# A change to a kernel

A Trainium2 kernel in raw Bass. Each change is traced through the code before it is run; then its result is given, and at the end why.

## The inputs

From the reference program:

~~~python
kernel_name = 'mk_gps_d2_gnn_r16_f355c3'
~~~

The reference program's inputs, by name, type and shape:

~~~text
x: float32 [625, 768]
src: int32 [10000]
dst: int32 [10000]
edge_type_3: int32 [10000]
node_type_3: int32 [625]
L0_gnn_node_emb: float32 [3, 128]
L0_gnn_w_rel1: float32 [3, 896, 896]
L0_gnn_w_root1: float32 [896, 896]
L0_gnn_b1: float32 [896]
L0_gnn_w_rel2: float32 [3, 896, 768]
L0_gnn_w_root2: float32 [896, 768]
L0_gnn_b2: float32 [768]
L0_gnn_w_rel3: float32 [3, 768, 768]
L0_gnn_w_root3: float32 [768, 768]
L0_gnn_b3: float32 [768]
L0_mix_W_qkv: float32 [768, 2304]
L0_mix_b_qkv: float32 [2304]
L0_mix_W_proj: float32 [768, 768]
L0_mix_b_proj: float32 [768]
L0_mix_random_features: float32 [256, 64]
L0_ffn_w_fc: float32 [192, 768]
L0_ffn_b_fc: float32 [192]
L0_ffn_w_proj: float32 [768, 192]
L0_ffn_b_proj: float32 [768]
L0_ffn_alpha_e: float32 [3]
L0_ffn_alpha_r: float32 [3]
L1_gnn_W: float32 [768, 768]
L1_gnn_b: float32 [768]
L1_mix_W_qkv: float32 [768, 2304]
L1_mix_W_proj: float32 [768, 768]
L1_mix_b_proj: float32 [768]
L1_mix_gamma: float32 [768]
L1_mix_beta: float32 [768]
L1_mix_random_features: float32 [256, 64]
L1_ffn_Wg_s: float32 [1, 768, 1536]
L1_ffn_Wu_s: float32 [1, 768, 1536]
L1_ffn_Wd_s: float32 [1, 1536, 768]
L1_ffn_Wg_r: float32 [8, 768, 1536]
L1_ffn_Wu_r: float32 [8, 768, 1536]
L1_ffn_Wd_r: float32 [8, 1536, 768]
L1_ffn_W_router: float32 [768, 8]
L1_ffn_expert_bias: float32 [8]
~~~

## The kernel

This version passes the check below. Parts that the changes do not touch are left out, as marked.

~~~python
from contextlib import ExitStack
import numpy as np
import concourse.bass as bass
from concourse import mybir
F32 = mybir.dt.float32
F32R = mybir.dt.float32r
BF16 = mybir.dt.bfloat16
F16 = mybir.dt.float16
I32 = mybir.dt.int32
U32 = mybir.dt.uint32
ALU = mybir.AluOpType
ACT = mybir.ActivationFunctionType
AX = mybir.AxisListType
P = 128
NODES = 625
TT = (NODES + P - 1) // P
TS = [min(P, NODES - P * t) for t in range(TT)]
ROWS = [(t, 0, P) for t in range(TT - 1)] + [(TT - 1, 0, 112), (TT - 1, 112, TS[TT - 1])]
HN = 314
NT = 2 * HN
D = 768
KD = D // P
# ... lines 23 to 28 left out
RELS = 3
# ... lines 30 to 39 left out
WE_MIX, WE_GNN, WE_MOE = KD * 256, K1 * 256, KD * 384
RING_SLOTS = 2
# ... lines 42 to 46 left out
        self.raw = k.sb("ring_raw", [P, RING_SLOTS, WE_GNN], F32)
        self.hi = k.sb("ring_hi", [P, RING_SLOTS, WE_GNN], F32R)
        self.lo = k.sb("ring_lo", [P, RING_SLOTS, WE_GNN], F32R)
        self.loaded = [k.lasting_sem(f"ring_loaded{i}") for i in range(RING_SLOTS)]
# ... lines 51 to 55 left out
class Stream:
    def __init__(self, ring, chunks):
        self.ring, self.chunks, self.base = ring, chunks, len(ring.parts)
        ring.parts += [len(parts) for _, _, parts in chunks]
        self.freed = {}
        self.next = None
    def split(self, n):
        return self.ring.lo_done, self.base + n + 1
    def views(self, n):
        kt, cols, _ = self.chunks[n]
        slot = (self.base + n) % RING_SLOTS
        return [b[:, slot, 0:kt * cols].rearrange("p (k c) -> p k c", c=cols) for b in (self.ring.hi, self.ring.lo)]
def load_chunk(sp, st, n):
    g, ring = st.base + n, st.ring
    kt, cols, parts = st.chunks[n]
    if g >= RING_SLOTS:
        sp.wait_ge(ring.lo_done, g - RING_SLOTS + 1)
    dst = ring.raw[:, g % RING_SLOTS, 0:kt * cols].rearrange("p (k c) -> p k c", c=cols)
    for c0, c1, src in parts:
        sp.dma_start(dst[:, :, c0:c1], src).then_inc(ring.loaded[g % RING_SLOTS], 16)
def split_chunk(pool, st, n):
    g, ring = st.base + n, st.ring
    size = st.chunks[n][0] * st.chunks[n][1]
    raw, hi, lo = [b[:, g % RING_SLOTS, 0:size] for b in (ring.raw, ring.hi, ring.lo)]
# ... lines 80 to 86 left out
def stream_loads(sp, st):
    for n in range(RING_SLOTS, len(st.chunks)):
        load_chunk(sp, st, n)
    if st.next:
        preload(sp, st.next)
# ... lines 92 to 97 left out
    g, ring = st.base + n, st.ring
# ... lines 99 to 101 left out
def ring_low(dve, st, n):
    if n == len(st.chunks):
        return ring_low(dve, st.next, 0)
    g, ring = st.base + n, st.ring
    size = st.chunks[n][0] * st.chunks[n][1]
    raw, hi, lo = [b[:, g % RING_SLOTS, 0:size] for b in (ring.raw, ring.hi, ring.lo)]
    dve.wait_ge(ring.hi_done, g + 1)
    dve.tensor_tensor(lo, raw, hi.bitcast(F32), ALU.subtract).then_inc(ring.lo_done, 1)
# ... lines 110 to 112 left out
V_CHUNK = (0, 1, 3)
# ... lines 114 to 122 left out
def square_chunks(w):
    return [one_chunk(w, 256, c * 256) for c in range(D // 256)]
# ... lines 125 to 130 left out
def split_product(pe, out, lhs, rhs, first, last):
    for i, (a, b) in enumerate(((0, 0), (0, 1), (1, 0))):
        mm = pe.matmul(out, lhs[a], rhs[b], start=(first and i == 0), stop=(last and i == 2))
    return mm
# ... lines 135 to 142 left out
def feature_major(t):
    return t[:].rearrange("p t d -> p (t d)")[:, 0:KD * NT].rearrange("p (j n) -> p j n", n=NT)
# ... lines 145 to 154 left out
    ts = TS[t]
    for j in range(KD):
        bank = k.banks[2 * (t % 2) + j // 4]
        mm = pe.transpose(bank[:, (j % 4) * P:(j % 4) * P + ts], src[0:ts, j * P:(j + 1) * P], k.ident[0:ts, 0:ts])
# ... lines 159 to 162 left out
        src = k.banks[2 * (t % 2) + b][:, 0:(j1 - j0) * P].rearrange("p (j n) -> p j n", n=P)[:, :, 0:TS[t]]
# ... lines 164 to 167 left out
        src = k.banks[2 * (t % 2) + b][:, 0:(j1 - j0) * P].rearrange("p (j n) -> p j n", n=P)[:, :, 0:TS[t]]
        ins = dve.tensor_tensor(dst[:, j0:j1, 1, t * P:t * P + TS[t]], src,
                                dst[:, j0:j1, 0, t * P:t * P + TS[t]].bitcast(F32), ALU.subtract)
    ins.then_inc(lo_done, 1)
def norm_stats(dve, link, k, src, mean_var):
    for t in range(TT):
        ts = TS[t]
        for h in range(2):
            ins = dve.bn_stats(k.bn[0:ts, t, h, :], src[0:ts, t, h * 384:(h + 1) * 384])
        link(ins)
        dve.bn_aggr(mean_var[0:ts, t, :], k.bn[0:ts, t, :, :].rearrange("p h s -> p (h s)"))
# ... lines 179 to 185 left out
        block = ctx.enter_context(k.nc.Block())
        @block.gpsimd
        def _(pool):
            k.clear_last(pool)
# ... lines 190 to 204 left out
        def _(act):
            act.wait_ge(s["var_ready"], 1)
            act.activation(k.root[:], k.ve[:], ACT.Sqrt).then_inc(s["root_ready"], 1)
            for t in range(TT):
                to_feature_major_act(act, k, k.xt, t, s["turned"], s["hi_done"])
        @block.tensor
        def _(pe):
            for t in range(TT):
                pe.wait_ge(s["xn_ready"], t + 1)
                if t >= 2:
                    pe.wait_ge(s["lo_done"], t - 1)
                turn_tile(pe, k, xn[:, t % slots, :], t).then_inc(s["turned"], 1)
def rsqrt_of_var(dve, link, k, s):
    link(dve.tensor_copy(k.ve[:, 0:1], k.mv[:, 0, 1:2]))
    link(dve.tensor_scalar(k.ve[:], k.mv[:, :, 1], EPS, None, ALU.add))
    rsqrt_of_ve(dve, link, k, s)
def rsqrt_of_ve(dve, link, k, s):
    dve.tensor_copy(k.tmp5[:], k.ve[:]).then_inc(s["var_ready"], 1)
    dve.wait_ge(s["root_ready"], 1)
    link(dve.reciprocal(k.rstd[:], k.root[:]))
    link(dve.tensor_tensor(k.tmp5[:], k.rstd[:], k.rstd[:], ALU.mult))
    link(dve.tensor_tensor(k.tmp5[:], k.tmp5[:], k.ve[:], ALU.mult))
    link(dve.tensor_scalar(k.tmp5[:], k.tmp5[:], -0.5, 1.5, ALU.mult, ALU.add))
    link(dve.tensor_tensor(k.rstd[:], k.rstd[:], k.tmp5[:], ALU.mult))
def phase_attend(k, name, second, b_qkv, rf):
    FUNC = ACT.Exp if second else ACT.Relu
    KV_SCALE = 1.0 / MF if second else 1.0 / (DH * MF)
    with ExitStack() as ctx:
        k.begin(ctx)
        st = k.streams[name]
# ... lines 235 to 242 left out
        at_f = feature_major(k.a)
# ... lines 244 to 255 left out
            k.x_dram = k.nc.dram_tensor("x_dram", (NODES, D), F32).ap()
# ... lines 257 to 266 left out
        block = ctx.enter_context(k.nc.Block())
# ... lines 268 to 284 left out
        def _(sp):
            if second:
                for t, r0, r1 in ROWS:
                    sp.dma_start(k.x_dram[t * P + r0:t * P + r1, :], k.x[r0:r1, t, :]).then_inc(s["saved"], 16)
            stream_loads(sp, st)
# ... lines 290 to 423 left out
        def _(act):
# ... lines 425 to 479 left out
            for p in range(PAIRS):
# ... lines 481 to 519 left out
                if second:
                    if p >= 1:
                        act.wait_ge(s["at_out"], p)
                    for n, hd in enumerate((1, 0)):
                        act.wait_ge(s["at_mm"], 2 * p + n + 1)
                        act.activation(halves(den[own(hd), :]), num_pair(hd)[other(hd), :, 0:HN], ACT.Identity,
                                       bias=tiny[other(hd), 0:1]).then_inc(s["den_f"], 1)
# ... lines 527 to 534 left out
        def _(dve):
# ... lines 536 to 598 left out
            for p in range(PAIRS):
# ... lines 600 to 631 left out
                dve.tensor_tensor(kv[:, 1, :, :], kvf[:], kv[:, 0, :, :].bitcast(F32), ALU.subtract).then_inc(s["kv_lo"], 1)
                if p + 1 < PAIRS:
                    qk_low(p + 1, QUERIES)
                if second:
                    for n, hd in enumerate((1, 0)):
                        dve.wait_ge(s["at_mm"], 2 * p + n + 1)
                        dve.tensor_copy(halves(at_f[own(hd), p, :]), num_pair(hd)[own(hd), :, 0:HN]).then_inc(s["num_f"], 1)
                    dve.wait_ge(s["den_f"], 2 * p + 2)
                    link(dve.reciprocal(den, den))
                    dve.wait_ge(s["num_f"], 2 * p + 2)
                    dve.tensor_tensor(at_f[:, p, :], at_f[:, p, :], den, ALU.mult).then_inc(s["at_out"], 1)
                if p + 6 <= len(st.chunks):
# ... lines 644 to 679 stand in the diff
            k.clear_last(pool)
        @block.tensor
        def _(pe):
            for c in range(3):
                pe.wait_ge(*st.split(c))
                wh = st.views(c)
                for t in range(TT):
                    i = c * TT + t
                    if i >= 2:
                        pe.wait_ge(s["proj_out"], i - 1)
                    for j in range(KD):
                        if i == 0:
                            pe.wait_ge(s["t_lo"], j + 1)
                        mm = split_product(pe, k.banks[4 + i % 2][0:TS[t], 0:256],
# ... lines 694 to 700 stand in the diff
                            for u in range(TT):
                                for h in range(2):
                                    pe.matmul(k.pair[0][:, h, 0:HN], k.ones[:], k.C[:, r, u, h * HN:(h + 1) * HN],
                                              start=(r == 0 and u == 0), stop=(r == RELS - 1 and u == TT - 1))
                        pe.wait_ge(s["over_made"], 1)
                        pe.matmul(k.banks[7][:, 0:2], k.ones[:], over[:], start=True, stop=True).then_inc(s["check_mm"], 1)
# ... lines 707 to 744 stand in the diff
            def upper_digits(t):
                dve.wait_ge(s["quot"], t + 1)
                if t >= 2:
                    dve.wait_ge(s["quot2"], t - 1)
                dve.tensor_scalar(upper[:, t % 2, :], quot[:, t % 2, :], TO_INT, -TO_INT, ALU.add, ALU.add)\
                    .then_inc(s["upper"], 1)
            def digits(t):
                up = upper[:, t % 2, :]
                dve.wait_ge(s["upper"], t + 1)
                dve.scalar_tensor_tensor(k.C[:, 0, t, :], up, -float(BASE), raw[:, t, :], ALU.mult, ALU.add)\
                    .then_inc(s["low"], 1)
                dve.wait_ge(s["quot2"], t + 1)
                dve.tensor_scalar(k.C[:, 2, t, :], quot2[:, t % 2, :], TO_INT, -TO_INT, ALU.add, ALU.add)\
                    .then_inc(s["top_digit"], 1)
                dve.wait_ge(s["top_digit"], t + 1)
# ... lines 760 to 762 left out
            def decode(step):
                if step % 2 == 0:
                    upper_digits(step // 2)
                else:
                    digits(step // 2)
            def largest():
                dve.wait_ge(s["decoded"], TT)
                link(dve.tensor_reduce(checks[:, TT:TT + 1], checks[:, 0:TT], AX.X, ALU.max))
                dve.tensor_scalar(over[:], checks[:, TT:TT + 1].broadcast_to([P, 2]), float(BASE), None, ALU.is_ge)\
                    .then_inc(s["over_made"], 1)
            def steps_to_take():
# ... lines 774 to 778 left out
                link(dve.tensor_tensor(c, a, b, ALU.add))
                link(dve.tensor_scalar(d, c, 0.5, None, ALU.is_gt))
                dve.tensor_scalar(k.steps[:], d, float(STEPS - 1), 1.0, ALU.mult, ALU.add)
                dve.tensor_scalar(k.slots[:, 0:1], d, -float(RELS), float(RELS), ALU.mult, ALU.add)
# ... lines 783 to 836 stand in the diff
TO_INT = 1.5 * 2 ** 23
def count_pieces():
    pieces, seen = [], set()
    for s in range(TT):
# ... lines 841 to 854 left out
def phase_start(k, src, dst, edge_type):
    flat = k.psum[:].rearrange("p b n -> p (b n)")
    with ExitStack() as ctx:
# ... lines 858 to 866 left out
        raw = k.sb("n0_raw", [P, TT * NT], F32)
# ... lines 868 to 870 left out
        block = ctx.enter_context(k.nc.Block())
# ... lines 872 to 895 left out
        def _(dve):
# ... lines 897 to 904 left out
            def low(i):
                t, j0, j1 = X_TURNS[i]
                dve.wait_ge(s["hi_done"], i + 1)
                at = slice(t * P, t * P + TS[t])
# ... lines 909 to 928 left out
            for t in range(TT):
                ts = TS[t]
# ... lines 931 to 993 left out
            "loaded", "iota_made", "chain", "hot", "tile_mm", "added", "recounted",
            "emb_loaded", "own_made", "emb_made", "emb_ready", "emb_hi"))
        block = ctx.enter_context(k.nc.Block())
# ... lines 997 to 1000 left out
        def _(sp):
            for i, e in enumerate((src, dst, edge_type)):
                sp.dma_start(edges_i[:, i, :], e.rearrange("(p j) -> p j", p=EP)).then_inc(s["loaded"], 16)
            sp.dma_start(emb_sb[:], node_emb).then_inc(s["emb_loaded"], 16)
            for r in range(RELS):
                sp.dma_start(type_i[r:r + 1, :], node_type.rearrange("(a n) -> a n", a=1)).then_inc(s["emb_loaded"], 16)
        @block.gpsimd
        def _(pool):
            k.clear_last(pool)
            pool.iota(iota_i[:], [[1, SW]], base=0, channel_multiplier=0).then_inc(s["iota_made"], 1)
            pool.iota(own[:], [[0, 1]], base=0, channel_multiplier=1,
                      allow_small_or_imprecise_dtypes=True).then_inc(s["own_made"], 1)
# ... lines 1013 to 1055 left out
        def _(act):
            act.wait_ge(s["emb_ready"], 1)
            act.activation(halves(k.et[:, 0, 0, :]), k.pair[3][:, :, 0:HN], ACT.Copy).then_inc(s["emb_hi"], 1)
# ... lines 1059 to 1075 left out
def phase_rgcn(k, name, h_in, h_out, d_in, d_out, bias, layer):
    kt, mt = d_in // P, d_out // P
    cuts = column_cuts(d_out)
    with ExitStack() as ctx:
        k.begin(ctx)
        st = k.streams[name]
        y = k.sb(f"{name}_y", [P, 2, TT, 2, 256], F32R)
        room = k.a[:].rearrange("p t d -> p (t d)")
        acc = room[:, RELS * NT:(RELS + 2) * NT].rearrange("p (m n) -> p m n", m=2)
        part = room[:, (RELS + 2) * NT:(RELS + 3) * NT]
# ... lines 1086 to 1104 left out
        block = ctx.enter_context(k.nc.Block())
        @block.sync
        def _(sp):
            sp.dma_start(b[:], bias.rearrange("(m p) -> p m", p=P), allow_slow_non_contiguous=True).then_inc(s["small"], 16)
            stream_loads(sp, st)
# ... lines 1110 to 1124 left out
        def _(pe):
# ... lines 1126 to 1136 left out
            for kind, c, r in jobs:
# ... lines 1138 to 1153 left out
                for m in range(w // P):
# ... lines 1155 to 1169 left out
                    else:
                        pe.wait_ge(*st.split(4 * c + 3))
                        wh = st.views(4 * c + 3)
# ... lines 1173 to 1258 left out
        block = ctx.enter_context(k.nc.Block())
        @block.gpsimd
        def _(pool):
            k.clear_last(pool)
# ... lines 1263 to 1289 left out
def gnn_block(k, I):
    with ExitStack() as ctx:
        k.enter(ctx)
        k.gnn = k.sb("gnn_sb", [P, (RELS * TT + 2 * K1) * NT], F32R)
        k.C_or_spare = k.gnn[:, 0:(RELS + 1) * TT * NT].rearrange("p (r t n) -> p r t n", t=TT, n=NT)
        k.C = k.C_or_spare[:, 0:RELS]
        k.ones = k.sb("ones_r", [P, P], F32R)
        k.steps = k.sb("count_steps", [P, 1], I32)
# ... lines 1298 to 1304 stand in the diff
        hb = k.gnn[:, RELS * TT * NT:].rearrange("p (j a n) -> p j a n", j=K1, a=2)
        first = lambda j: k.xt[:, j, :, :] if j < KD else k.et[:, 0, :, :]
        second = lambda j: hb[:, j, :, :]
        phase_rgcn(k, "g1", first, second, D1, D1, I["L0_gnn_b1"], 0)
        phase_rgcn(k, "g2", second, first, D1, D, I["L0_gnn_b2"], 1)
# ... lines 1310 to 1315 left out
def phase_ffn(k, name, w_fc, b_fc, w_proj, b_proj, alpha_e, alpha_r):
    with ExitStack() as ctx:
# ... lines 1318 to 1328 left out
        bp = k.sb(f"{name}_bp", [P, D], F32)
# ... lines 1330 to 1336 left out
        block = ctx.enter_context(k.nc.Block())
        @block.gpsimd
        def _(pool):
            k.clear_last(pool)
# ... lines 1341 to 1343 left out
        def _(sp):
            sp.dma_start(al[:, 0:3], alpha_e.partition_broadcast(P)).then_inc(s["loaded"], 16)
            sp.dma_start(al[:, 3:6], alpha_r.partition_broadcast(P)).then_inc(s["loaded"], 16)
            sp.dma_start(fc[:], w_fc.rearrange("(g p) d -> p g d", p=HP)).then_inc(s["loaded"], 16)
            sp.dma_start(pr[:], w_proj.rearrange("(k p) h -> p k h", p=P)).then_inc(s["loaded"], 16)
            sp.dma_start(bf[:], b_fc.rearrange("(g p) -> p g", p=HP), allow_slow_non_contiguous=True).then_inc(s["loaded"], 16)
            sp.dma_start(bp[:], b_proj.partition_broadcast(P)).then_inc(s["loaded"], 16)
        @block.vector
        def _(dve):
# ... lines 1353 to 1394 left out
            for i in range(2 * TT):
                t, c = divmod(i, 2)
                x = k.x[0:TS[t], t, c * 384:(c + 1) * 384]
                dve.wait_ge(s["o_mm"], i + 1)
                dve.tensor_tensor(x, k.banks[4 + i % 2][0:TS[t], 0:384], x, ALU.add).then_inc(s["o_read"], 1)
        @block.scalar
        def _(act):
            act.wait_ge(s["w_f"], 1)
            act.activation(w0[:, 0, :, :], w0f[:], ACT.Copy).then_inc(s["w_hi"], 1)
            act.activation(w1[:, 0, :, :], w1f[:], ACT.Copy).then_inc(s["w_hi"], 1)
            for g in range(2):
                act.wait_ge(s["g_in"], g + 1)
                act.activation(g2[:, g, :], g1[:, g, :], ACT.Tanh, scale=GELU_C).then_inc(s["g_tanh"], 1)
            for g in range(2):
                act.wait_ge(s["h_f"], g + 1)
                act.activation(h[:, g, 0, :], hf[:, g, :], ACT.Copy).then_inc(s["h_hi"], 1)
        @block.tensor
        def _(pe):
# ... lines 1413 to 1429 left out
            for i in range(2 * TT):
                t, c = divmod(i, 2)
                if i >= 2:
                    pe.wait_ge(s["o_read"], i - 1)
                for g in range(2):
                    mm = split_product(pe, k.banks[4 + i % 2][0:TS[t], 0:384],
# ... lines 1436 to 1552 stand in the diff
FEWEST_JOBS = (2 * NODES + BLK - 1) // BLK
SPARE = TT * P
TABLES = 4
def phase_router(k, name, w_router, bias, shared_src):
    with ExitStack() as ctx:
# ... lines 1558 to 1564 left out
        at_f = k.sb(f"{name}_at_f", [P, TT, 8], F32)
# ... lines 1566 to 1579 left out
        ones = k.sb(f"{name}_ones", [P, P], BF16)
# ... lines 1581 to 1583 left out
        before = k.sb(f"{name}_before", [P, EXPERTS + 1], F32)
        prod = k.sb(f"{name}_prod", [P, TT, 2, EXPERTS], F32)
        at = k.sb(f"{name}_at", [P, TT, 2], F32)
# ... lines 1587 to 1597 left out
        block = ctx.enter_context(k.nc.Block())
        @block.sync
        def _(sp):
            sp.dma_start(wf[:], weight_view(w_router)).then_inc(s["loaded"], 16)
            sp.dma_start(b[:], bias.partition_broadcast(P)).then_inc(s["loaded"], 16)
            for i in range(RAW):
                load_shared(sp, k, shared_src, i, i)
            for t, r0, r1 in ROWS:
                sp.dma_start(k.xn_dram[t * P + r0:t * P + r1, :], k.a[r0:r1, t, :]).then_inc(s["kept"], 16)
            sp.wait_ge(s["kept"], 16 * len(ROWS))
# ... lines 1608 to 1618 left out
        def _(act):
            act.wait_ge(s["loaded"], 32)
            act.activation(w[:, 0, :, :], wf[:], ACT.Copy).then_inc(s["w_hi"], 1)
            act.wait_ge(s["gap_made"], 1)
            act.activation(ex[:], gap[:], ACT.Exp).then_inc(s["ex_made"], 1)
            act.wait_ge(s["wt_made"], 1)
            act.activation(wt_hl[:, 0, :, :], wt[:], ACT.Copy).then_inc(s["wt_hi"], 1)
        @block.tensor
        def _(pe):
# ... lines 1628 to 1645 left out
            for i in range(2 * TT):
                ts = TS[i // 2]
# ... lines 1648 to 1651 left out
        def _(dve):
# ... lines 1653 to 1664 left out
            for t in range(TT):
                ts = TS[t]
# ... lines 1667 to 1741 left out
RAW = 3
# ... lines 1743 to 1756 left out
        raw = k.moe_raw[:, 0:RAW * WE_MOE].rearrange("p (s n) -> p s n", s=RAW)
# ... lines 1758 to 1765 left out
        loaded = k.moe_loaded
        block = ctx.enter_context(k.nc.Block())
# ... lines 1768 to 1806 left out
            def views(half, i):
                spl = (half * CH + i) % SPL
                return [w[:, spl, :].rearrange("p (k c) -> p k c", c=GC) for w in (whi, wlo)]
# ... lines 1810 to 1905 left out
                    dve.tensor_tensor(x, out_bank(half, i)[0:ts, 0:GC], x, ALU.add).then_inc(s["o_read"], 1)
            run(dve, unit)
CH_COLS = 512
CH_ELEMS = KD // 2 * CH_COLS
HCH = F_MOE // CH_COLS
DC = D // 2
# ... lines 1912 to 1916 left out
RAWS = 9
SHARED_RAWS = 6
HIGH_LEAD = 6
LOW_LEAD = 5
LOADED_BY = (0, 1, 3, 2, 4, 5)
# ... lines 1922 to 1929 left out
        c, part = divmod(i, 4)
# ... lines 1931 to 1933 left out
    src = routed_chunk(weights, i)
    dst = k.moe_raw[:, i * CH_ELEMS:(i + 1) * CH_ELEMS].rearrange("p (k c) -> p k c", k=src.shape[1])
    sp.dma_start(dst, src).then_inc(k.moe_loaded[LOADED_BY[i]], 16)
def phase_routed_experts(k, name, routed, out):
    with ExitStack() as ctx:
        k.begin(ctx)
        more = k.sb(f"{name}_more", [P, (RAWS - SHARED_RAWS) * CH_ELEMS], F32)
        raw = [(k.moe_raw if r < SHARED_RAWS else more)[:, q * CH_ELEMS:(q + 1) * CH_ELEMS]
               for r, q in ((r, r % SHARED_RAWS) for r in range(RAWS))]
# ... lines 1943 to 1960 left out
        loaded = [k.moe_loaded[i] for i in LOADED_BY] + [k.sem(f"{name}_loaded{r}") for r in range(SHARED_RAWS, RAWS)]
        block = ctx.enter_context(k.nc.Block())
# ... lines 1963 to 2132 left out
        def _(pe):
# ... lines 2134 to 2145 left out
            def widen(j, i):
                wait_low(pe, j, i)
                c, part = divmod(i, 4)
# ... lines 2149 to 2158 left out
            def narrow(j, i):
# ... lines 2160 to 2164 left out
                for half in range(2):
                    cols = slice(half * DC, (half + 1) * DC)
# ... lines 2167 to 2224 left out
    def sb(self, name, shape, dt):
        return self.inner.enter_context(self.nc.sbuf_tensor(name, shape, dt))
# ... lines 2227 to 2236 left out
def build(nc, I, out):
    with ExitStack() as ctx:
# ... lines 2239 to 2242 left out
        k.banks = [psum[:, b, :] for b in range(8)]
# ... lines 2244 to 2246 left out
        k.xt = k.sb("xt_sb", [P, KD, 2, NT], F32R)
        k.ident = k.sb("ident", [P, P], F32)
        k.one = k.sb("one", [P, 1], F32)
        k.bn = k.sb("bn", [P, TT, 2, 6], F32)
        k.mv = k.sb("mv", [P, TT, 2], F32)
        k.ve = k.sb("ve", [P, TT], F32)
        k.root = k.sb("root", [P, TT], F32)
        k.rstd = k.sb("rstd", [P, TT], F32)
# ... lines 2255 to 2257 left out
        ring = Ring(k)
        k.streams = {
            "m0": Stream(ring, attend_chunks(I["L0_mix_W_qkv"])),
            "p0": Stream(ring, square_chunks(I["L0_mix_W_proj"])),
            "g1": Stream(ring, rgcn_chunks(I["L0_gnn_w_rel1"], I["L0_gnn_w_root1"])),
# ... lines 2263 to 2270 stand in the diff
            st.next = after
        k.raw_dram = nc.dram_tensor("count_raw_dram", (P, TT * NT), F32).ap()
        k.raw_saved = k.lasting_sem("raw_saved")
        k.summed = k.lasting_sem("counts_summed")
        phase_start(k, I["src"], I["dst"], I["edge_type_3"])
        phase_attend(k, "m0", False, I["L0_mix_b_qkv"], I["L0_mix_random_features"])
        gnn_block(k, I)
        phase_norm(k, "n1")
        phase_ffn(k, "f0", I["L0_ffn_w_fc"], I["L0_ffn_b_fc"], I["L0_ffn_w_proj"], I["L0_ffn_b_proj"],
# ... lines 2280 to 2287 stand in the diff
def kernel(**inputs):
    import numpy as _np
    import concourse.bacc as _bacc
    from concourse import mybir as _mybir
# ... lines 2292 to 2302 left out
~~~

## The check

Each version is built for the chip and then run in the instruction-level simulator with its race detector on. The run must end, and the outputs must be finite and agree with the reference within bounds. A version can fail by a data race, a semaphore race, a deadlock, NaN or inf, wrong values, a read of memory that it has not written, or a refusal by the build. The simulator fills memory that was never written with NaN and refuses most reads of bytes that still belong to an earlier tile.

## Change 1, to the kernel above

~~~diff
--- before.py
+++ after.py
@@ -644,36 +644,29 @@
                     ring_low(dve, st, p + 6)
 CHECK_AT = 12
 INVERSE_AT = (0, 1, 2, 3, 6, 7)
-def phase_project(k, name, second, b_proj, x_src, gamma=None, beta=None):
+def phase_project(k, name, b_proj, x_src):
     with ExitStack() as ctx:
         k.begin(ctx)
         st = k.streams[name]
-        at = k.sb(f"{name}_at", [P, KD, 2, NT], F32R) if second else \
-            k.gnn[:, RELS * TT * NT:(RELS * TT + 2 * KD) * NT].rearrange("p (j a n) -> p j a n", j=KD, a=2)
+        at = k.gnn[:, RELS * TT * NT:(RELS * TT + 2 * KD) * NT].rearrange("p (j a n) -> p j a n", j=KD, a=2)
         bp = k.sb(f"{name}_bp", [P, D], F32)
         at_f = feature_major(k.a)
-        if second:
-            gb = k.sb(f"{name}_gb", [P, 2, D], F32)
-            y_sb = k.sb(f"{name}_y", [P, TT, D], F32)
-        else:
-            raw = k.sb("count_raw", [P, TT, NT], F32)
-            quot = k.sb("digit_quot", [P, 2, NT], F32)
-            upper = k.sb("digit_upper", [P, 2, NT], F32)
-            quot2 = k.sb("digit_quot2", [P, 2, NT], F32)
-            shift = k.sb("digit_shift", [P, 1], F32)
-            over = k.sb("count_over", [P, 2], F32R)
-            checks = k.sb("count_checks", [P, TT + 5], F32)
+        raw = k.sb("count_raw", [P, TT, NT], F32)
+        quot = k.sb("digit_quot", [P, 2, NT], F32)
+        upper = k.sb("digit_upper", [P, 2, NT], F32)
+        quot2 = k.sb("digit_quot2", [P, 2, NT], F32)
+        shift = k.sb("digit_shift", [P, 1], F32)
+        over = k.sb("count_over", [P, 2], F32R)
+        checks = k.sb("count_checks", [P, TT + 5], F32)
         s = signals(k, name, (
-            "small", "x_loaded", "chain", "t_hi", "t_lo", "proj_mm", "proj_out", "var_ready", "root_ready", "raw_loaded", "ones_f", "ones_r",
+            "small", "x_loaded", "chain", "t_hi", "t_lo", "proj_mm", "proj_out", "raw_loaded", "ones_f", "ones_r",
             "shift_made", "quot", "upper", "quot2", "low", "top_digit", "decoded", "over_made", "check_mm"))
         st.freed.update({c: (s["proj_mm"], TT * (c + 1)) for c in range(3)})
-        smalls = 3 if second else 1
         block = ctx.enter_context(k.nc.Block())
         @block.sync
         def _(sp):
-            if not second:
-                sp.wait_ge(k.raw_saved, 16)
-                sp.dma_start(raw[:].rearrange("p t n -> p (t n)"), k.raw_dram).then_inc(s["raw_loaded"], 16)
+            sp.wait_ge(k.raw_saved, 16)
+            sp.dma_start(raw[:].rearrange("p t n -> p (t n)"), k.raw_dram).then_inc(s["raw_loaded"], 16)
             stream_loads(sp, st)
         @block.gpsimd
         def _(pool):
@@ -694,7 +687,7 @@
                                            [at[:, j, a, t * P:t * P + TS[t]] for a in range(2)],
                                            [w[:, j, :] for w in wh], j == 0, j == KD - 1)
                     mm.then_inc(s["proj_mm"], 1)
-                    if not second and i == CHECK_AT:
+                    if i == CHECK_AT:
                         pe.wait_ge(s["ones_r"], 1)
                         pe.wait_ge(s["decoded"], TT)
                         for r in range(RELS):
@@ -707,38 +700,29 @@
         @block.scalar
         def _(act):
             act.dma_start(bp[:], b_proj.partition_broadcast(P)).then_inc(s["small"], 16)
-            if second:
-                act.dma_start(gb[:, 0, :], gamma.partition_broadcast(P)).then_inc(s["small"], 16)
-                act.dma_start(gb[:, 1, :], beta.partition_broadcast(P)).then_inc(s["small"], 16)
             for t, r0, r1 in ROWS:
                 act.dma_start(k.x[r0:r1, t, :], x_src[t * P + r0:t * P + r1, :]).then_inc(s["x_loaded"], 16)
             for t in range(KD):
                 act.activation(at[:, t, 0, :], at_f[:, t, :], ACT.Copy).then_inc(s["t_hi"], 1)
             ring_high(act, st, 1)
-            if not second:
-                act.wait_ge(s["ones_f"], 1)
-                act.activation(k.ones[:], quot[:, 0, 0:P], ACT.Copy).then_inc(s["ones_r"], 1)
-                act.wait_ge(s["shift_made"], 1)
-                act.wait_ge(s["ones_r"], 1)
-                act.wait_ge(s["raw_loaded"], 16)
-                for t in range(TT):
-                    if t >= 2:
-                        act.wait_ge(s["upper"], t - 1)
-                    act.activation(quot[:, t % 2, :], raw[:, t, :], ACT.Identity, bias=shift[:, 0:1],
-                                   scale=1.0 / BASE).then_inc(s["quot"], 1)
-                    act.wait_ge(s["upper"], t + 1)
-                    if t >= 2:
-                        act.wait_ge(s["top_digit"], t - 1)
-                    act.activation(quot2[:, t % 2, :], upper[:, t % 2, :], ACT.Identity, bias=shift[:, 0:1],
-                                   scale=1.0 / BASE).then_inc(s["quot2"], 1)
-                    if t == 2:
-                        ring_high(act, st, 2)
-                ring_high(act, st, 3)
-            if second:
-                ring_high(act, st, 2)
-                ring_high(act, st, 3)
-                act.wait_ge(s["var_ready"], 1)
-                act.activation(k.root[:], k.ve[:], ACT.Sqrt).then_inc(s["root_ready"], 1)
+            act.wait_ge(s["ones_f"], 1)
+            act.activation(k.ones[:], quot[:, 0, 0:P], ACT.Copy).then_inc(s["ones_r"], 1)
+            act.wait_ge(s["shift_made"], 1)
+            act.wait_ge(s["ones_r"], 1)
+            act.wait_ge(s["raw_loaded"], 16)
+            for t in range(TT):
+                if t >= 2:
+                    act.wait_ge(s["upper"], t - 1)
+                act.activation(quot[:, t % 2, :], raw[:, t, :], ACT.Identity, bias=shift[:, 0:1],
+                               scale=1.0 / BASE).then_inc(s["quot"], 1)
+                act.wait_ge(s["upper"], t + 1)
+                if t >= 2:
+                    act.wait_ge(s["top_digit"], t - 1)
+                act.activation(quot2[:, t % 2, :], upper[:, t % 2, :], ACT.Identity, bias=shift[:, 0:1],
+                               scale=1.0 / BASE).then_inc(s["quot2"], 1)
+                if t == 2:
+                    ring_high(act, st, 2)
+            ring_high(act, st, 3)
         @block.vector
         def _(dve):
             link = Link(dve, s["chain"])
@@ -783,54 +767,30 @@
                 dve.memset(k.slots[:, 1:STEPS // RELS], 0)
                 for r in range(1, RELS):
                     dve.memset(k.slots[:, r * (STEPS // RELS):(r + 1) * (STEPS // RELS)], r)
-            if not second:
-                dve.memset(quot[:, 0, 0:P], 1.0).then_inc(s["ones_f"], 1)
-                dve.memset(shift[:], -(BASE / 2 - 1) / BASE).then_inc(s["shift_made"], 1)
+            dve.memset(quot[:, 0, 0:P], 1.0).then_inc(s["ones_f"], 1)
+            dve.memset(shift[:], -(BASE / 2 - 1) / BASE).then_inc(s["shift_made"], 1)
             for j in range(KD):
                 dve.wait_ge(s["t_hi"], j + 1)
                 dve.tensor_tensor(at[:, j, 1, :], at_f[:, j, :], at[:, j, 0, :].bitcast(F32), ALU.subtract)\
                     .then_inc(s["t_lo"], 1)
             ring_low(dve, st, 1)
-            dve.wait_ge(s["small"], 16 * smalls)
+            dve.wait_ge(s["small"], 16)
             dve.wait_ge(s["x_loaded"], 16 * len(ROWS))
-            y_all = y_sb if second else k.x
-            if second:
-                for t in range(TT):
-                    ins = dve.tensor_scalar(y_sb[0:TS[t], t, :], k.x[0:TS[t], t, :], k.mv[0:TS[t], t, 0:1],
-                                            k.rstd[0:TS[t], t:t + 1], ALU.subtract, ALU.mult)
-                link(ins)
             for t in range(TT):
-                ins = dve.tensor_tensor(y_all[0:TS[t], t, :], y_all[0:TS[t], t, :], bp[0:TS[t], :], ALU.add)
+                ins = dve.tensor_tensor(k.x[0:TS[t], t, :], k.x[0:TS[t], t, :], bp[0:TS[t], :], ALU.add)
             link(ins)
             for i in range(3 * TT):
                 c, t = i // TT, i % TT
-                y = y_all[0:TS[t], t, c * 256:(c + 1) * 256]
+                y = k.x[0:TS[t], t, c * 256:(c + 1) * 256]
                 dve.wait_ge(s["proj_mm"], i + 1)
                 dve.tensor_tensor(y, k.banks[4 + i % 2][0:TS[t], 0:256], y, ALU.add).then_inc(s["proj_out"], 1)
-                if not second:
-                    if i < 2 * TT:
-                        decode(i)
-                    if i == 2 * TT - 1:
-                        largest()
+                if i < 2 * TT:
+                    decode(i)
+                if i == 2 * TT - 1:
+                    largest()
                 if i in (TT, 2 * TT):
                     ring_low(dve, st, 1 + i // TT)
-            if not second:
-                steps_to_take()
-            if second:
-                dve.wait_ge(s["proj_out"], 3 * TT)
-                norm_stats(dve, link, k, y_sb, k.mv)
-                rsqrt_of_var(dve, link, k, s)
-                for op in range(4):
-                    for t in range(TT):
-                        ts = TS[t]
-                        y = y_sb[0:ts, t, :]
-                        if op == 0:
-                            ins = dve.tensor_scalar(y, y, k.mv[0:ts, t, 0:1], k.rstd[0:ts, t:t + 1], ALU.subtract, ALU.mult)
-                        elif op == 3:
-                            ins = dve.tensor_tensor(k.x[0:ts, t, :], k.x[0:ts, t, :], y, ALU.add)
-                        else:
-                            ins = dve.tensor_tensor(y, y, gb[0:ts, op - 1, :], ALU.mult if op == 1 else ALU.add)
-                    link(ins)
+            steps_to_take()
 UNROLL = 16
 SW = TT * P
 BASE = 256
@@ -1298,7 +1258,7 @@
         k.slots = k.sb("count_slots", [P, STEPS], I32)
         k.inv = k.a[:].rearrange("p t d -> p (t d)")[:, 0:RELS * NT].rearrange("p (r n) -> p r n", r=RELS)
         k.total_dram = k.nc.dram_tensor("count_total_dram", (P, TT * NT), F32).ap()
-        phase_project(k, "p0", False, I["L0_mix_b_proj"], I["x"])
+        phase_project(k, "p0", I["L0_mix_b_proj"], I["x"])
         k.enter(ctx)
         k.et = k.sb("et_sb", [P, 1, 2, NT], F32R)
         phase_recount(k, I["src"], I["dst"], I["edge_type_3"], I["L0_gnn_node_emb"], I["node_type_3"])
@@ -1436,117 +1396,220 @@
                                        [h[:, g, a, t * P:t * P + TS[t]] for a in range(2)],
                                        [w1[:, a, g, c * 384:(c + 1) * 384] for a in range(2)], g == 0, g == 1)
                 mm.then_inc(s["o_mm"], 1)
-def phase_gcn(k, name, bias):
+DEGREES_AT = 8
+LOOPS_AT = 6
+ROOT_AT = TT + 1
+def phase_mix_out(k, name, b_proj, gamma, beta, x_src, bias):
+    UNITS = 3 * TT
+    BANKS = 6
     with ExitStack() as ctx:
         k.begin(ctx)
         st = k.streams[name]
-        total = k.sb(f"{name}_total", [P, TT, NT], F32)
+        room = k.sb(f"{name}_room", [P, 2 * TT * D], F32R)
+        at = room[:, 0:KD * 2 * NT].rearrange("p (j a n) -> p j a n", j=KD, a=2)
+        y = room[:].rearrange("p (t a d) -> p t a d", t=TT, a=2)
+        at_f = feature_major(k.a)
+        total = k.a[:].rearrange("p t d -> p (t d)")[:, 0:TT * NT].rearrange("p (t n) -> p t n", n=NT)
         adj = k.sb(f"{name}_adj", [P, TT, NT], F32R)
+        y_sb = k.sb(f"{name}_y", [P, TT, D], F32)
+        rows = k.sb(f"{name}_rows", [P, 4, D], F32)
+        bp, gm, bt, bg = [rows[:, i, :] for i in range(4)]
         ones = k.sb(f"{name}_ones", [P, 2], F32)
-        y = k.sb(f"{name}_y", [P, TT, 2, D], F32R)
-        yf = k.sb(f"{name}_yf", [P, 2, 256], F32)
-        bp = k.sb(f"{name}_bp", [P, D], F32)
+        shift = k.sb(f"{name}_shift", [P, TT], F32)
+        deg = k.sb(f"{name}_deg", [P, TT], F32)
+        deg_root = k.sb(f"{name}_deg_root", [P, TT], F32)
+        deg_tmp = k.sb(f"{name}_deg_tmp", [P, TT], F32)
+        dinv = k.sb(f"{name}_dinv", [P, TT], F32)
         s = signals(k, name, (
-            "loaded", "chain", "ones_made", "deg_mm", "var_ready", "root_ready", "looped", "adj_made", "y_mm", "y_f",
+            "rows_loaded", "x_loaded", "total_loaded", "chain", "shift_made", "t_hi", "t_lo", "xn_made", "u_mm", "proj_out",
+            "looped", "adj_made", "deg_mm", "deg_ready", "deg_root", "dinv_made", "var_ready", "root_ready", "normed",
             "y_hi", "y_lo", "o_mm", "o_read"))
-        st.freed.update({c: (s["y_mm"], TT * (c + 1)) for c in range(3)})
+        st.freed.update({n: (s["u_mm"], TT * (n + 1)) for n in range(6)})
         block = ctx.enter_context(k.nc.Block())
+        def unit_bank(u):
+            return k.banks[u % BANKS]
         @block.sync
         def _(sp):
-            sp.dma_start(total[:].rearrange("p t n -> p (t n)"), k.total_dram).then_inc(s["loaded"], 16)
-            sp.dma_start(bp[:], bias.partition_broadcast(P)).then_inc(s["loaded"], 16)
-            stream_loads(sp, st)
+            for t, r0, r1 in ROWS:
+                sp.dma_start(k.x[r0:r1, t, :], x_src[t * P + r0:t * P + r1, :]).then_inc(s["x_loaded"], 16)
+            for i, row in enumerate((b_proj, gamma, beta, bias)):
+                sp.dma_start(rows[:, i, :], row.partition_broadcast(P)).then_inc(s["rows_loaded"], 16)
+            load_chunk(sp, st, 2)
+            sp.wait_ge(s["t_lo"], KD)
+            sp.dma_start(total.rearrange("p t n -> p (t n)"), k.total_dram).then_inc(s["total_loaded"], 16)
+            for n in range(3, 6):
+                load_chunk(sp, st, n)
         @block.gpsimd
         def _(pool):
             k.clear_last(pool)
+        @block.tensor
+        def _(pe):
+            def bank_free(u):
+                v = u - BANKS
+                if v >= 2 * UNITS:
+                    pe.wait_ge(s["o_read"], v - 2 * UNITS + 1)
+                elif v >= UNITS:
+                    pe.wait_ge(s["y_lo"], v - UNITS + 1)
+                elif v >= 0:
+                    pe.wait_ge(s["proj_out"], v + 1)
+            for u in range(2 * UNITS):
+                n, t = divmod(u, TT)
+                if t == 0:
+                    pe.wait_ge(*st.split(n))
+                wh = st.views(n)
+                bank_free(u)
+                src = at if u < UNITS else k.xt
+                for j in range(KD):
+                    if u == 0:
+                        pe.wait_ge(s["t_lo"], j + 1)
+                    mm = split_product(pe, unit_bank(u)[0:TS[t], 0:256],
+                                       [src[:, j, a, t * P:t * P + TS[t]] for a in range(2)],
+                                       [w[:, j, :] for w in wh], j == 0, j == KD - 1)
+                mm.then_inc(s["u_mm"], 1)
+                if u == DEGREES_AT:
+                    pe.wait_ge(s["looped"], 1)
+                    for t in range(TT):
+                        for v in range(TT):
+                            mm = pe.matmul(k.banks[7][0:TS[t], 2 * t:2 * t + 2], total[0:TS[v], v, t * P:t * P + TS[t]],
+                                           ones[0:TS[v], :], start=(v == 0), stop=(v == TT - 1))
+                    mm.then_inc(s["deg_mm"], 1)
+            pe.wait_ge(s["adj_made"], 1)
+            pe.wait_ge(s["y_lo"], UNITS)
+            for i in range(2 * TT):
+                t, c = divmod(i, 2)
+                bank_free(2 * UNITS + i)
+                for v in range(TT):
+                    for a in range(2):
+                        mm = pe.matmul(unit_bank(2 * UNITS + i)[0:TS[t], 0:384], adj[0:TS[v], v, t * P:t * P + TS[t]],
+                                       y[0:TS[v], v, a, c * 384:(c + 1) * 384],
+                                       start=(v == 0 and a == 0), stop=(v == TT - 1 and a == 1))
+                mm.then_inc(s["o_mm"], 1)
+        @block.scalar
+        def _(act):
+            for j in range(KD):
+                act.activation(at[:, j, 0, :], at_f[:, j, :], ACT.Copy).then_inc(s["t_hi"], 1)
+            ring_high(act, st, 1)
+            act.wait_ge(s["shift_made"], 1)
+            act.wait_ge(s["x_loaded"], 16 * len(ROWS))
+            for t in range(TT):
+                act.activation(y_sb[0:TS[t], t, :], k.x[0:TS[t], t, :], ACT.Identity, bias=shift[0:TS[t], t:t + 1],
+                               scale=k.rstd[0:TS[t], t:t + 1]).then_inc(s["xn_made"], 1)
+            ring_high(act, st, 2)
+            act.wait_ge(s["looped"], 1)
+            act.activation(adj[:], total, ACT.Copy).then_inc(s["adj_made"], 1)
+            ring_high(act, st, 3)
+            act.wait_ge(s["deg_ready"], 1)
+            act.activation(deg_root[:], deg[:], ACT.Sqrt).then_inc(s["deg_root"], 1)
+            ring_high(act, st, 4)
+            act.wait_ge(s["dinv_made"], 1)
+            for i in range(UNITS):
+                c, t = divmod(i, TT)
+                act.wait_ge(s["u_mm"], UNITS + i + 1)
+                act.activation(y[0:TS[t], t, 0, c * 256:(c + 1) * 256], unit_bank(UNITS + i)[0:TS[t], 0:256], ACT.Copy,
+                               scale=dinv[0:TS[t], t:t + 1]).then_inc(s["y_hi"], 1)
+                if i == TT - 1:
+                    ring_high(act, st, 5)
+                if i == ROOT_AT:
+                    act.wait_ge(s["var_ready"], 1)
+                    act.activation(k.root[:], k.ve[:], ACT.Sqrt).then_inc(s["root_ready"], 1)
+                if ROOT_AT + 1 <= i < ROOT_AT + 1 + TT:
+                    t = i - ROOT_AT - 1
+                    if t == 0:
+                        act.wait_ge(s["shift_made"], 2)
+                    act.activation(y_sb[0:TS[t], t, :], y_sb[0:TS[t], t, :], ACT.Identity, bias=shift[0:TS[t], t:t + 1],
+                                   scale=k.rstd[0:TS[t], t:t + 1]).then_inc(s["normed"], 1)
         @block.vector
         def _(dve):
             link = Link(dve, s["chain"])
-            link(dve.memset(ones[:], 1.0))
-            ring_low(dve, st, 1)
-            dve.wait_ge(s["loaded"], 32)
-            for t in range(TT):
+            def mean_shift():
+                dve.scalar_tensor_tensor(shift[:], k.mv[:, :, 0], -1.0, k.rstd[:], ALU.mult, ALU.mult)\
+                    .then_inc(s["shift_made"], 1)
+            def inverse_degrees():
+                dve.wait_ge(s["deg_mm"], 1)
+                for t in range(TT):
+                    ins = dve.tensor_copy(deg[0:TS[t], t:t + 1], k.banks[7][0:TS[t], 2 * t:2 * t + 1])
+                link(ins)
+                dve.tensor_copy(deg_tmp[:], deg[:]).then_inc(s["deg_ready"], 1)
+                dve.wait_ge(s["deg_root"], 1)
+                link(dve.reciprocal(dinv[:], deg_root[:]))
+                link(dve.tensor_tensor(deg_tmp[:], dinv[:], dinv[:], ALU.mult))
+                link(dve.tensor_tensor(deg_tmp[:], deg_tmp[:], deg[:], ALU.mult))
+                link(dve.tensor_scalar(deg_tmp[:], deg_tmp[:], -0.5, 1.5, ALU.mult, ALU.add))
+                dve.tensor_tensor(dinv[:], dinv[:], deg_tmp[:], ALU.mult).then_inc(s["dinv_made"], 1)
+                dve.wait_ge(s["dinv_made"], 1)
+            def stats(t):
                 ts = TS[t]
-                ins = dve.tensor_tensor(total[0:ts, t, t * P:t * P + ts], total[0:ts, t, t * P:t * P + ts],
-                                        k.ident[0:ts, 0:ts], ALU.add)
-            ins.then_inc(s["looped"], 1)
-            for t in range(TT):
-                ins = dve.tensor_tensor(k.x[0:TS[t], t, :], k.x[0:TS[t], t, :], bp[0:TS[t], :], ALU.add)
-            link(ins)
-            dve.wait_ge(s["deg_mm"], 1)
-            link(dve.memset(k.ve[:], 1.0))
-            for t in range(TT):
-                ins = dve.tensor_copy(k.ve[0:TS[t], t:t + 1], k.banks[7][0:TS[t], 2 * t:2 * t + 1])
-            link(ins)
-            rsqrt_of_ve(dve, link, k, s)
+                for h in range(2):
+                    ins = dve.bn_stats(k.bn[0:ts, t, h, :], y_sb[0:ts, t, h * 384:(h + 1) * 384])
+                link(ins)
+                dve.bn_aggr(k.mv[0:ts, t, :], k.bn[0:ts, t, :, :].rearrange("p h s -> p (h s)"))
+            def add_rows(t):
+                return dve.tensor_tensor(k.x[0:TS[t], t, :], k.x[0:TS[t], t, :], bt[0:TS[t], :], ALU.add)
             def y_low(i):
                 c, t = divmod(i, TT)
+                cols = slice(c * 256, (c + 1) * 256)
                 dve.wait_ge(s["y_hi"], i + 1)
-                dve.tensor_tensor(y[0:TS[t], t, 1, c * 256:(c + 1) * 256], yf[0:TS[t], i % 2, :],
-                                  y[0:TS[t], t, 0, c * 256:(c + 1) * 256].bitcast(F32), ALU.subtract).then_inc(s["y_lo"], 1)
-            for i in range(3 * TT):
+                dve.scalar_tensor_tensor(y[0:TS[t], t, 1, cols], unit_bank(UNITS + i)[0:TS[t], 0:256], dinv[0:TS[t], t:t + 1],
+                                         y[0:TS[t], t, 0, cols].bitcast(F32), ALU.mult, ALU.subtract).then_inc(s["y_lo"], 1)
+            mean_shift()
+            dve.memset(ones[:], 1.0)
+            link(dve.memset(deg[:], 1.0))
+            for j in range(KD):
+                dve.wait_ge(s["t_hi"], j + 1)
+                dve.tensor_tensor(at[:, j, 1, :], at_f[:, j, :], at[:, j, 0, :].bitcast(F32), ALU.subtract)\
+                    .then_inc(s["t_lo"], 1)
+            ring_low(dve, st, 1)
+            dve.wait_ge(s["rows_loaded"], 64)
+            dve.tensor_tensor(bt, bt, bg, ALU.add)
+            for t in range(TT):
+                dve.wait_ge(s["xn_made"], t + 1)
+                ins = dve.tensor_tensor(y_sb[0:TS[t], t, :], y_sb[0:TS[t], t, :], bp[0:TS[t], :], ALU.add)
+            link(ins)
+            for i in range(UNITS):
                 c, t = divmod(i, TT)
-                dve.wait_ge(s["y_mm"], i + 1)
-                if i >= 2:
-                    dve.wait_ge(s["y_lo"], i - 1)
-                dve.tensor_scalar(yf[0:TS[t], i % 2, :], k.banks[i % 2][0:TS[t], 0:256], k.rstd[0:TS[t], t:t + 1], None,
-                                  ALU.mult).then_inc(s["y_f"], 1)
-                if i >= 1:
-                    y_low(i - 1)
+                part = y_sb[0:TS[t], t, c * 256:(c + 1) * 256]
+                dve.wait_ge(s["u_mm"], i + 1)
+                dve.tensor_tensor(part, unit_bank(i)[0:TS[t], 0:256], part, ALU.add).then_inc(s["proj_out"], 1)
                 if i == TT:
                     ring_low(dve, st, 2)
-            y_low(3 * TT - 1)
+                if i == LOOPS_AT:
+                    dve.wait_ge(s["total_loaded"], 16)
+                    for t in range(TT):
+                        ts = TS[t]
+                        ins = dve.tensor_tensor(total[0:ts, t, t * P:t * P + ts], total[0:ts, t, t * P:t * P + ts],
+                                                k.ident[0:ts, 0:ts], ALU.add)
+                    ins.then_inc(s["looped"], 1)
+                if i == 2 * TT:
+                    ring_low(dve, st, 3)
+                if i == 2 * TT + 2:
+                    inverse_degrees()
+            ring_low(dve, st, 4)
+            dve.wait_ge(s["proj_out"], UNITS)
+            for i in range(UNITS):
+                y_low(i)
+                if i < TT:
+                    stats(i)
+                if i == TT - 1:
+                    ring_low(dve, st, 5)
+                if i == TT:
+                    rsqrt_of_var(dve, link, k, s)
+                    mean_shift()
+                if i in (TT + 1, TT + 2):
+                    add_rows(2 * (i - TT - 1))
+                    link(add_rows(2 * (i - TT - 1) + 1))
+                if i == TT + 3:
+                    link(add_rows(TT - 1))
+                if TT + 4 <= i < 2 * TT + 4:
+                    t = i - TT - 4
+                    dve.wait_ge(s["normed"], t + 1)
+                    link(dve.tensor_tensor(y_sb[0:TS[t], t, :], y_sb[0:TS[t], t, :], gm[0:TS[t], :], ALU.mult))
+                    link(dve.tensor_tensor(k.x[0:TS[t], t, :], k.x[0:TS[t], t, :], y_sb[0:TS[t], t, :], ALU.add))
             for i in range(2 * TT):
                 t, c = divmod(i, 2)
                 x = k.x[0:TS[t], t, c * 384:(c + 1) * 384]
                 dve.wait_ge(s["o_mm"], i + 1)
-                dve.scalar_tensor_tensor(x, k.banks[2 + i % 2][0:TS[t], 0:384], k.rstd[0:TS[t], t:t + 1], x,
+                dve.scalar_tensor_tensor(x, unit_bank(2 * UNITS + i)[0:TS[t], 0:384], dinv[0:TS[t], t:t + 1], x,
                                          ALU.mult, ALU.add).then_inc(s["o_read"], 1)
-        @block.scalar
-        def _(act):
-            ring_high(act, st, 1)
-            act.wait_ge(s["looped"], 1)
-            act.activation(adj[:], total[:], ACT.Copy).then_inc(s["adj_made"], 1)
-            act.wait_ge(s["var_ready"], 1)
-            act.activation(k.root[:], k.ve[:], ACT.Sqrt).then_inc(s["root_ready"], 1)
-            for i in range(3 * TT):
-                c, t = divmod(i, TT)
-                act.wait_ge(s["y_f"], i + 1)
-                act.activation(y[0:TS[t], t, 0, c * 256:(c + 1) * 256], yf[0:TS[t], i % 2, :], ACT.Copy).then_inc(s["y_hi"], 1)
-                if i == TT - 1:
-                    ring_high(act, st, 2)
-        @block.tensor
-        def _(pe):
-            pe.wait_ge(s["looped"], 1)
-            for t in range(TT):
-                for u in range(TT):
-                    mm = pe.matmul(k.banks[7][0:TS[t], 2 * t:2 * t + 2], total[0:TS[u], u, t * P:t * P + TS[t]],
-                                   ones[0:TS[u], :], start=(u == 0), stop=(u == TT - 1))
-            mm.then_inc(s["deg_mm"], 1)
-            for c in range(3):
-                pe.wait_ge(*st.split(c))
-                wh = st.views(c)
-                for t in range(TT):
-                    i = c * TT + t
-                    if i >= 2:
-                        pe.wait_ge(s["y_f"], i - 1)
-                    for j in range(KD):
-                        mm = split_product(pe, k.banks[i % 2][0:TS[t], 0:256],
-                                           [k.xt[:, j, a, t * P:t * P + TS[t]] for a in range(2)],
-                                           [v[:, j, :] for v in wh], j == 0, j == KD - 1)
-                    mm.then_inc(s["y_mm"], 1)
-            pe.wait_ge(s["adj_made"], 1)
-            pe.wait_ge(s["y_lo"], 3 * TT)
-            for i in range(2 * TT):
-                t, c = divmod(i, 2)
-                if i >= 2:
-                    pe.wait_ge(s["o_read"], i - 1)
-                for u in range(TT):
-                    for a in range(2):
-                        mm = pe.matmul(k.banks[2 + i % 2][0:TS[t], 0:384], adj[0:TS[u], u, t * P:t * P + TS[t]],
-                                       y[0:TS[u], u, a, c * 384:(c + 1) * 384],
-                                       start=(u == 0 and a == 0), stop=(u == TT - 1 and a == 1))
-                mm.then_inc(s["o_mm"], 1)
 BLK = P
 JOBS = (2 * NODES + EXPERTS * (BLK - 1)) // BLK
 JC = JOBS + 1
@@ -2263,8 +2326,7 @@
             "g2": Stream(ring, rgcn_chunks(I["L0_gnn_w_rel2"], I["L0_gnn_w_root2"])),
             "g3": Stream(ring, rgcn_chunks(I["L0_gnn_w_rel3"], I["L0_gnn_w_root3"])),
             "m1": Stream(ring, attend_chunks(I["L1_mix_W_qkv"])),
-            "p1": Stream(ring, square_chunks(I["L1_mix_W_proj"])),
-            "gc": Stream(ring, square_chunks(I["L1_gnn_W"])),
+            "p1": Stream(ring, square_chunks(I["L1_mix_W_proj"]) + square_chunks(I["L1_gnn_W"])),
         }
         in_order = list(k.streams.values())
         for st, after in zip(in_order, in_order[1:]):
@@ -2280,8 +2342,7 @@
                   I["L0_ffn_alpha_e"], I["L0_ffn_alpha_r"])
         phase_norm(k, "n2")
         phase_attend(k, "m1", True, None, I["L1_mix_random_features"])
-        phase_project(k, "p1", True, I["L1_mix_b_proj"], k.x_dram, I["L1_mix_gamma"], I["L1_mix_beta"])
-        phase_gcn(k, "gc", I["L1_gnn_b"])
+        phase_mix_out(k, "p1", I["L1_mix_b_proj"], I["L1_mix_gamma"], I["L1_mix_beta"], k.x_dram, I["L1_gnn_b"])
         first_ctx.close()
         k.enter(ctx)
         experts_block(k, I, out)
~~~

### Trace

1. Hunks in order.
 - `phase_project` loses its `second` branch. `at` is always the `k.gnn` view, `small` is waited at 16, and DVE works on `k.x`.
 - The p0 call is shortened.
 - `phase_gcn` is replaced by `phase_mix_out`, which adds `room` (shared by `at` and `y`), `total` inside `k.a`, `adj`, `y_sb`, `rows`, degree buffers, banks 0 to 5 in rotation, bank 7, and new semaphores.
 - Streams "p1" and "gc" merge into six chunks.
 - The two calls become one.

2. p0. ACT issues one `small` DMA, so 16 is the right count. `s["x_loaded"]`, `raw_loaded` and the digit waits are unchanged. The removed `var_ready` and `root_ready` were used only under `second`. DVE keeps `decode(i)` for i<10 and `largest()` at i=9. Nothing is altered for this phase.

3. Space. `room` is 2*5*768*4 = 30720 B, `adj` 12560, `y_sb` 15360, `rows` 12288, the small buffers about 110: about 71 KB. The old gcn phase took about 61 KB. p0 holds `k.gnn` at 29*628*4 = 72848 B (with K1=7, as the one-tile `k.et` implies), `count_raw` 12560, three digit pairs 15072 and `bp` 3072, more than 100 KB over the same permanent buffers. The growth fits beneath that.

4. Does `total` overwrite `at_f` too early? `at_f` covers 6*628 = 3768 of the 3840 elements of `k.a`, and `total` covers 3140. SP waits `s["t_lo"], KD`. Each `t_lo` comes from the DVE subtraction that reads `at_f[:, j, :]`, and that one follows `t_hi` j+1 from ACT's read. All readers have completed by then. DVE edits the diagonal after `total_loaded` 16. PE and ACT read it after `looped`, and nobody writes it later.

5. Does `y` overwrite `at` while PE reads it? `at` takes 7536 of 7680 elements. ACT's first `y` write waits `u_mm` >= 16, so units 0 to 14, the only PE readers of `at`, are done. DVE's low write waits `y_hi`, which carries the same order. The final matmuls wait `y_lo` 15.

6. Banks. Units 0 to 5 take fresh banks. Unit 6 waits `proj_out` 1, unit 14 waits 9, unit 20 (v=14) waits 15. Unit 21 (v=15) waits `y_lo` 1 and unit 29 waits 9. Output i=0 is unit 30, bank 0, v=24, `y_lo` 10. i=6 has v=30 and `o_read` 1; i=9 waits 4. A unit in the second half is read by ACT and then by DVE; `y_low` waits `y_hi` i+1, so two engines never read one bank together. ACT can run ahead only into another unit's bank, since PE refills a bank only after `y_lo`. Degrees use bank 7 alone, and DVE reads after `deg_mm`. The Trainium skill's PSUM page says that a second group's `first_mm` clears bits and not data; each two-column degree group is complete before the next starts, so earlier columns survive.

7. Ring. SP loads chunk 2 (after low 0), then chunks 3, 4, 5 after lows 1, 2, 3. DVE makes low 1 early, low 2 at i=5, low 3 at i=10, low 4 after i=14, low 5 at second-loop i=4. ACT makes the highs 1 to 5 in the same order. `freed[n]` is `u_mm` 5(n+1), which matches five units per chunk. The body of `ring_high` is left out; with slot reuse it needs chunk n-2: high 2 needs 5, high 3 needs 10, high 4 needs 15, high 5 needs 20. None depends on its own output. The old call reaching `st.next` is gone, as is the next stream.

8. Deadlock walk, first half. ACT makes six `t_hi`, high 1, then waits `shift_made` 1, which DVE issues first of all. DVE adds `bp` after each `xn_made`. PE runs units 0 to 5 without `proj_out`, so ACT's high 2 gets its 5. DVE i=6 needs `u_mm` 7; unit 6 needs `proj_out` 1. Then `looped` is raised. PE waits for it only after unit 8, so there is no circle. ACT casts `adj`, makes high 3 at 10 units and waits `deg_ready`. DVE at i=12 has `deg_mm` available, raises `deg_ready` and receives `deg_root`. ACT's high 4 wants 15 units: unit 14 needs `proj_out` 9, already passed.

9. Second half. PE unit 15 needs low 3, made at i=10; unit 20 needs low 4. DVE `y_low(4)` waits `y_hi` 5; ACT then makes high 5 with `u_mm` at 20 already, and DVE low 5 follows. At i=5 DVE waits `root_ready`. ACT gives it after its i=6, which needs `u_mm` 22: unit 21 needs only `y_lo` 1, while six have been made. ACT i=7 waits `shift_made` 2, raised next by DVE. `normed` 1 to 5 come at ACT i=7 to 11; DVE takes them at i=9 to 13. Each is already ahead in ACT's stream.

10. Statistic hazards. Could the second `mean_shift` change `shift`, or `rsqrt_of_var` change `k.rstd`, under ACT's first pass? DVE waited `xn_made` for all five tiles before any `proj_out`. `stats` follows `proj_out` 15. The last `bn_aggr` is separated from its read by `y_low(5)` and the linked copy in `rsqrt_of_var`. ACT's in-place pass over `y_sb` follows `shift_made` 2, after all statistics.

11. Fresh reads. `deg` is set to 1.0 in full and linked before the partial copies, so `dinv` has no stale rows. `ones` is ordered before PE by the later `looped`. `bt` is rewritten once after `rows_loaded` 64, with many linked instructions before `add_rows`. `mean_shift` reads `k.mv[:, :, 0]` on 128 partitions, though tile 4 has 113 rows. `rsqrt_of_var` already reads `k.mv[:, :, 1]` at full height, which shows that column is filled; the line that fills column 0 is left out. This stays a residual risk.

12. Values. ACT gives x*rstd - mean*rstd, the same as before. Then `bp`, the projection and the second norm follow; x + (beta + gcn bias) + gamma*y + dinv*(adj product) equals the old sum. The high and low parts are both taken from psum*dinv. `add_rows` covers 0,1 at i=6, 2,3 at i=7 and 4 at i=8, before the first `y_sb` addition at i=9.

13. Operands. `scalar_tensor_tensor` has one PSUM tensor input. The Trainium skill's ScalarE page states that scale and bias may be per-partition pointers, which covers `scale=dinv[...]`. Every compute operand starts at partition 0, and `y`, `adj` and `at` are F32R.

14. Forecast: no ordering, bank or value fault is found. The riskiest new access is `y` over `at`, closed by `act.wait_ge(s["u_mm"], UNITS + i + 1)`. The unseen fill of `k.mv` column 0 is the remaining doubt. The version is expected to pass.

Verdict before the run: it passes the check (chance of passing: 83 in 100).

### Result

The version passed the check. It also gave the right result on a Trainium2 chip.

## Why change 1 passed

A near version failed with a data race:

~~~text
RaceCondition: Single-core race (core 0)
READ(p1_dinv) without proper synchronization with prior op WRITE(p1_dinv) which is DVE instruction #1167, but this READ is only synchronized with DVE instructions through #1162.
Prior Instruction I-15018 : DVE TensorTensor wait:S[p1_chain]>=7 out=[dt.float32@p1_dinv_set:[[5, 128], [1, 5]]] in=[dt.float32@p1_dinv_set:[[5, 128], [1, 5]], dt.float32@p1_deg_tmp_set:[[5, 128], [1, 5]]] op=AluOpType.mult  update:S[p1_chain]++1
[cut]
~~~

From that version to this one:

~~~diff
--- before.py
+++ after.py
@@ -1423,5 +1423,5 @@
         s = signals(k, name, (
             "rows_loaded", "x_loaded", "total_loaded", "chain", "shift_made", "t_hi", "t_lo", "xn_made", "u_mm", "proj_out",
-            "looped", "adj_made", "deg_mm", "deg_ready", "deg_root", "var_ready", "root_ready", "normed",
+            "looped", "adj_made", "deg_mm", "deg_ready", "deg_root", "dinv_made", "var_ready", "root_ready", "normed",
             "y_hi", "y_lo", "o_mm", "o_read"))
         st.freed.update({n: (s["u_mm"], TT * (n + 1)) for n in range(6)})
@@ -1502,4 +1502,5 @@
             act.activation(deg_root[:], deg[:], ACT.Sqrt).then_inc(s["deg_root"], 1)
             ring_high(act, st, 4)
+            act.wait_ge(s["dinv_made"], 1)
             for i in range(UNITS):
                 c, t = divmod(i, TT)
@@ -1535,5 +1536,6 @@
                 link(dve.tensor_tensor(deg_tmp[:], deg_tmp[:], deg[:], ALU.mult))
                 link(dve.tensor_scalar(deg_tmp[:], deg_tmp[:], -0.5, 1.5, ALU.mult, ALU.add))
-                link(dve.tensor_tensor(dinv[:], dinv[:], deg_tmp[:], ALU.mult))
+                dve.tensor_tensor(dinv[:], dinv[:], deg_tmp[:], ALU.mult).then_inc(s["dinv_made"], 1)
+                dve.wait_ge(s["dinv_made"], 1)
             def stats(t):
                 ts = TS[t]
~~~

The easiest place to break is the hand-over of `dinv` from DVE to ACT inside the second half. ACT reads `scale=dinv[0:TS[t], t:t + 1]` from its first unit on. The waits before it do not cover the last write: `deg_ready` rides on `dve.tensor_copy(deg_tmp[:], deg[:])`, which precedes the reciprocal and the refinement. `u_mm` at 16 reaches back through unit 15 only to `proj_out` 10 and low 3, both earlier than `inverse_degrees()` at i=12.

The passing version puts `.then_inc(s["dinv_made"], 1)` on the final `dinv` product and `act.wait_ge(s["dinv_made"], 1)` before ACT's loop. `dve.wait_ge(s["dinv_made"], 1)` replaces the `link` for DVE's own later reads.

The near version incremented only `p1_chain` there. Its message names that write, DVE #1167, `op=AluOpType.mult`, and says the read is covered only through #1162. Counting back five compute instructions gives the copy that carries `deg_ready`, so the reader is likely ACT's first scaled copy; the message does not name it. The deciding rule comes from the overview skill page, that engines synchronize only through semaphores, and the message applies it.

The trace in hindsight. The forecast was right, but the trace never tested the hand-over on which the near version failed. Step 8 follows `deg_ready` and `deg_root` and stops; step 12 says both parts are "taken from psum*dinv" without asking what orders the `dinv` write before ACT's read. `dinv_made` appears in no step.

The remaining risks are closed soundly by steps 4 to 6 and 8 to 11, whose semaphore values and banks recount correctly. Step 3 rests on unseen permanent buffers, step 7 on the left-out body of `ring_high`, and step 11 on an unseen fill of `k.mv` column 0. The result settles the doubts on space and on that column: the build fitted and no NaN or unwritten read was reported.

To carry over. When a refined value is computed in several steps on one engine and read by another, check that the reader waits, directly or through another engine, on the increment of the last write or of a later compute instruction or drain of the writing engine, since an intermediate signal such as `deg_ready`, or a chain semaphore the reader never waits on, does not cover it.
